# VectorE takes over the max subtraction in the last two passes of the attention loop, with the matching exp order

A Trainium2 kernel in raw Bass, reviewed for correctness before it was run.

## The reference

~~~python
import numpy as np
import jax
import jax.numpy as jnp
def _softmax(x, axis=-1):
    return jax.nn.softmax(x, axis=axis)
def _gelu(x):
    return jax.nn.gelu(x, approximate=True)
def _silu(x):
    return jax.nn.silu(x)
def _sigmoid(x):
    return jax.nn.sigmoid(x)
def _layernorm(x, axis=-1, eps=1e-05):
    m = jnp.mean(x, axis=axis, keepdims=True)
    v = jnp.var(x, axis=axis, keepdims=True)
    return (x - m) / jnp.sqrt(v + eps)
def _scatter_add(tgt, idx, src, axis=0):
    return tgt.at[idx].add(src)
def _segment_sum(src, seg, n):
    return jax.ops.segment_sum(src, seg, n)
kernel_name = 'mk_recurrent_d1_jaxref_r8_d548a4'
def setup_inputs(seed: int=0):
    np.random.seed(seed)
    _w = jnp.asarray
    def _L0_attn_setup():
        import jax, jax.numpy as jnp
        import numpy as np
        import math
        INPUT_WIDTH = 128
        KEY_WIDTH = 64
        VALUE_WIDTH = 64
        NUM_HEADS = 16
        key = jax.random.key(seed)
        k_x, k_q, k_k, k_v, k_p = jax.random.split(key, 5)
        n, s = (2, 256)
        scale = 1.0 / math.sqrt(INPUT_WIDTH)
        X = jax.random.normal(k_x, (n, s, INPUT_WIDTH), dtype=jnp.float32)
        Wq = jax.random.uniform(k_q, (INPUT_WIDTH, NUM_HEADS * KEY_WIDTH), jnp.float32, -scale, scale)
        Wk = jax.random.uniform(k_k, (INPUT_WIDTH, NUM_HEADS * KEY_WIDTH), jnp.float32, -scale, scale)
        Wv = jax.random.uniform(k_v, (INPUT_WIDTH, NUM_HEADS * VALUE_WIDTH), jnp.float32, -scale, scale)
        p_scale = 1.0 / math.sqrt(NUM_HEADS * VALUE_WIDTH)
        Wpost = jax.random.uniform(k_p, (NUM_HEADS * VALUE_WIDTH, INPUT_WIDTH), jnp.float32, -p_scale, p_scale)
        return {'X': X, 'Wq': Wq, 'Wk': Wk, 'Wv': Wv, 'Wpost': Wpost}
    _L0_attn_in = _L0_attn_setup()
    def _L0_ffn_setup():
        import jax, jax.numpy as jnp
        import numpy as np
        BLOCK_SIZE = 32
        FP6_E2M3_MAX = 7.5
        def _build_fp6_e2m3_grid():
            vals = set()
            for bits in range(64):
                s = bits >> 5 & 1
                e = bits >> 3 & 3
                m = bits & 7
                v = m / 8.0 if e == 0 else (1.0 + m / 8.0) * 2.0 ** (e - 1)
                vals.add(-v if s else v)
            return np.array(sorted(vals), dtype=np.float32)
        _GRID = jnp.asarray(_build_fp6_e2m3_grid())
        def _nearest_on_grid(x, grid):
            idx = jnp.clip(jnp.searchsorted(grid, x), 0, grid.shape[0] - 1)
            idx_lo = jnp.maximum(idx - 1, 0)
            v_hi = grid[idx]
            v_lo = grid[idx_lo]
            return jnp.where(jnp.abs(x - v_lo) <= jnp.abs(x - v_hi), v_lo, v_hi)
        def _mx_quantize(t, eps=1e-30):
            rows, K = t.shape
            blocks = t.reshape(rows, K // BLOCK_SIZE, BLOCK_SIZE)
            scales = jnp.maximum(jnp.max(jnp.abs(blocks), axis=-1) / FP6_E2M3_MAX, eps)
            q = _nearest_on_grid(blocks / scales[..., None], _GRID)
            return (q, scales)
        key = jax.random.key(seed)
        k1, k2, k3 = jax.random.split(key, 3)
        x = jax.random.normal(k1, (8, 1024, 128), dtype=jnp.float32)
        weight = jax.random.normal(k2, (128, 128), dtype=jnp.float32) * 0.02
        bias = jax.random.normal(k3, (128,), dtype=jnp.float32) * 0.02
        return {'x': x, 'weight': weight, 'bias': bias}
    _L0_ffn_in = _L0_ffn_setup()
    _d = {'L0_attn_X': _L0_attn_in['X'], 'L0_attn_Wq': _L0_attn_in['Wq'], 'L0_attn_Wk': _L0_attn_in['Wk'], 'L0_attn_Wv': _L0_attn_in['Wv'], 'L0_attn_Wpost': _L0_attn_in['Wpost'], 'L0_ffn_weight': _L0_ffn_in['weight'], 'L0_ffn_bias': _L0_ffn_in['bias']}
    _x0 = _d['L0_attn_X']
    _d['L0_attn_X'] = jax.random.normal(jax.random.fold_in(jax.random.key(seed), 1), (4, 1024, 128), dtype=_x0.dtype)
    del _x0
    return _d
def reference(L0_attn_X, L0_attn_Wq, L0_attn_Wk, L0_attn_Wv, L0_attn_Wpost, L0_ffn_weight, L0_ffn_bias):
    def _L0_attn_ref(X, Wq, Wk, Wv, Wpost):
        import jax, jax.numpy as jnp
        import numpy as np
        import math
        INPUT_WIDTH = 128
        KEY_WIDTH = 64
        VALUE_WIDTH = 64
        NUM_HEADS = 16
        n, s, _ = X.shape
        Q = (X @ Wq).reshape(n, s, NUM_HEADS, KEY_WIDTH)
        K = (X @ Wk).reshape(n, s, NUM_HEADS, KEY_WIDTH)
        V = (X @ Wv).reshape(n, s, NUM_HEADS, VALUE_WIDTH)
        inv_sqrt_d = 1.0 / math.sqrt(KEY_WIDTH)
        raw_attn = jnp.einsum('bshe,bthe->bsth', Q, K * inv_sqrt_d)
        attn = jax.nn.softmax(raw_attn, axis=2)
        A = jnp.einsum('bsth,bthe->bshe', attn, V).reshape(n, s, NUM_HEADS * VALUE_WIDTH)
        A = jax.nn.gelu(A, approximate=False)
        P = A @ Wpost
        return X + P
    def _L0_ffn_ref(x, weight, bias):
        import jax, jax.numpy as jnp
        import numpy as np
        BLOCK_SIZE = 32
        FP6_E2M3_MAX = 7.5
        def _build_fp6_e2m3_grid():
            vals = set()
            for bits in range(64):
                s = bits >> 5 & 1
                e = bits >> 3 & 3
                m = bits & 7
                v = m / 8.0 if e == 0 else (1.0 + m / 8.0) * 2.0 ** (e - 1)
                vals.add(-v if s else v)
            return np.array(sorted(vals), dtype=np.float32)
        _GRID = jnp.asarray(_build_fp6_e2m3_grid())
        def _nearest_on_grid(x, grid):
            idx = jnp.clip(jnp.searchsorted(grid, x), 0, grid.shape[0] - 1)
            idx_lo = jnp.maximum(idx - 1, 0)
            v_hi = grid[idx]
            v_lo = grid[idx_lo]
            return jnp.where(jnp.abs(x - v_lo) <= jnp.abs(x - v_hi), v_lo, v_hi)
        def _mx_quantize(t, eps=1e-30):
            rows, K = t.shape
            blocks = t.reshape(rows, K // BLOCK_SIZE, BLOCK_SIZE)
            scales = jnp.maximum(jnp.max(jnp.abs(blocks), axis=-1) / FP6_E2M3_MAX, eps)
            q = _nearest_on_grid(blocks / scales[..., None], _GRID)
            return (q, scales)
        batch_shape = x.shape[:-1]
        in_features = x.shape[-1]
        x2 = x.astype(jnp.float32).reshape(-1, in_features)
        w2 = weight.astype(jnp.float32)
        xq, xs = _mx_quantize(x2)
        wq, ws = _mx_quantize(w2)
        xd = (xq * xs[..., None]).reshape(x2.shape)
        wd = (wq * ws[..., None]).reshape(w2.shape)
        out = xd @ wd.T + bias
        return out.reshape(*batch_shape, -1)
    x = L0_attn_X
    xn = _layernorm(x, axis=-1)
    s = _L0_attn_ref(xn, L0_attn_Wq, L0_attn_Wk, L0_attn_Wv, L0_attn_Wpost)
    g = _silu(_L0_ffn_ref(xn, L0_ffn_weight, L0_ffn_bias))
    x = x + s * g
    return x
_drawn_inputs = setup_inputs
def setup_inputs(seed=0):
    import zlib
    import numpy as np
    out = dict(_drawn_inputs(seed))
    spreads = {}
    factors = {'L0_attn_Wq': 8.0,
     'L0_attn_Wk': 8.0,
     'L0_attn_Wv': 8.0,
     'L0_attn_Wpost': 8.0,
     'L0_ffn_bias': 5.649}
    for name, (base, spread) in spreads.items():
        noise = np.random.default_rng([zlib.crc32(name.encode()), seed]).standard_normal(out[name].shape)
        drawn = base * np.exp(spread * noise) if base else spread * noise
        out[name] = jnp.asarray(drawn.astype(out[name].dtype))
    for name, factor in factors.items():
        out[name] = (out[name] * factor).astype(out[name].dtype)
    return out
~~~

## The kernel before

This version passed the check below.

Parts that the change does not touch are left out, as marked.

~~~python
from contextlib import ExitStack
import concourse.bass as bass
from concourse import mybir
def gated_attention_kernel(nc, x, wq, wk, wv, wpost, ffn_w, ffn_b, ident_in, neg_eye_in, out):
    F32, F32R = mybir.dt.float32, mybir.dt.float32r
    ALU, ACT, AX = mybir.AluOpType, mybir.ActivationFunctionType, mybir.AxisListType
    P = 128
    B, S, D = x.shape
    HD = wq.shape[1]
    DH = 64
    HP = HD // (2 * DH)
    NP = B * HP
    NT = B * S // P
    KT = S // P
    HALF = 512
    NS = 2 * NP
    QT = HALF // P
    NB = S // P
    QBK = 4
    SQ = 32
    LN_EPS, Q_EPS, Q_MAX, QB = 1e-5, 1e-30, 7.5, 32
    max_d = nc.dram_tensor("max_scratch", (2 * (HALF // P), P // SQ, SQ), F32, kind="Internal").ap()
    sum_d = nc.dram_tensor("sum_scratch", (2, P // SQ, SQ, HALF // SQ), F32, kind="Internal").ap()
    inv_d = nc.dram_tensor("inv_scratch", (2, HALF), F32, kind="Internal").ap()
    att_d = nc.dram_tensor("att_scratch", (NP, P, S), F32, kind="Internal").ap()
    x_t = x.rearrange("b (t p) d -> p (b t) d", p=P)
    out_t = out.rearrange("b (t p) d -> p (b t) d", p=P)
    def extras(s, r):
        n, half = s // 2, s % 2
        before, behind = [], []
        if half == 0 and n + 1 < NP and r == 3:
            (before if s > 0 else behind).append(("v", n + 1, 0))
            if s > 0:
                behind.append(("v", n + 1, 1))
        if half == 1:
            if r == 0 and n > 0:
                before.append(("turn_x", n - 1))
                behind.append(("ffn", n - 1))
            if r == 0 and n == 0:
                before.append(("w",))
                behind.append(("v", 1, 1))
            turned_now = n % HP == HP - 2 and n // HP + 1 < B
            if r == 1 and turned_now:
                before.append(("x", n // HP + 1, 0))
            if r == 3 and turned_now:
                behind.append(("x", n // HP + 1, 1))
            if r == 1:
                behind.append(("quant", n))
            if s == NS - 1 and r == 3:
                before.append(("turn_x", n))
                behind.append(("ffn", n))
        return before, behind
    def among(s, r):
        n = s // 2
        if s == 0:
            return (("q", 1, 0), ("k", 1, 0), ("k", 1, 1), ("q", 1, 1))[r]
        if s % 2 == 0 and n + 1 < NP and r < 3:
            return (("k", n + 1, 0), ("k", n + 1, 1), ("q", n + 1, 1))[r]
        if s % 2 == 1 and n + 2 < NP and r == 3:
            return ("q", n + 2, 0)
    def fills(s, r):
        if s == 0:
            return [(1 + k // 8, k % 8) for k in range(3 * r, 3 * r + 3)]
        at = (s + 1, 2 * r + 4) if r < 2 else (s + 2, 2 * r - 4)
        return [(at[0], at[1] + i) for i in (0, 1)] if at[0] < NS else []
    FILLS = [("v", 0, 0), ("v", 0, 1)]
    for s in range(NS):
        for r in range(4):
            FILLS += [among(s, r)] if among(s, r) else []
            for part in extras(s, r):
                FILLS += part
    PROJECTED = [among(s, r) for s in range(NS) for r in range(4) if among(s, r)]
    number = {use: i for i, use in enumerate(FILLS)}
    fill_number = {use: i for i, use in enumerate(u for u in FILLS if u[0] != "quant")}
    BY_VECTOR = ((0, 2, 4, 6), (0, 6))
    def by_vector(s, j):
        return s > 0 and j in BY_VECTOR[s % 2 if s < NS - 1 else 0]
    def order(s):
        return [j ^ 1 if by_vector(s, j - j % 2) else j for j in range(KT)]
    def exps_until(s, j):
        return KT * s + order(s).index(j) + 1
    def subtractions_until(s, j):
        done = sum(by_vector(e, i) for e in range(s) for i in range(KT))
        return done + sum(by_vector(s, i) for i in range(j + 1))
    own = [slice(0, DH), slice(DH, P)]
    halves = (slice(0, HALF), slice(HALF, S))
    with ExitStack() as ctx:
        sb = lambda n, s, d=F32: ctx.enter_context(nc.sbuf_tensor(n, s, d))
        sem = lambda n: ctx.enter_context(nc.semaphore(n))
        w_v = sb("w_v", [P, HD])
        xT = sb("xTs", [P, S])
        with ExitStack() as rounded:
            sbr = lambda n, s: rounded.enter_context(nc.sbuf_tensor(n, s, F32R))
            q_hi, q_lo = ([sbr(f"{n}{z}", [P, S]) for z in (0, 1)] for n in ("q_hi", "q_lo"))
            k_hi, k_lo = ([sbr(f"{n}{z}", [P, S]) for z in (0, 1)] for n in ("k_hi", "k_lo"))
            max_rows = [sbr(f"max_rows{z}", [P, HALF]) for z in (0, 1)]
            xT_hi, xT_lo = sbr("xT_hi", [P, S]), sbr("xT_lo", [P, S])
            wq_hi, wq_lo, wk_hi, wk_lo = (sbr(f"w{n}", [P, HD]) for n in ("q_hi", "q_lo", "k_hi", "k_lo"))
        q_hi_back, q_lo_back, k_hi_back = ([sb(f"{n}_back{z}", [P, S]) for z in (0, 1)] for n in ("q_hi", "q_lo", "k_hi"))
        k_lo_back = [sb(f"k_lo_back{z}", [P, S]) for z in (0, 1)]
        rows_back = [sb(f"rows_back{z}", [P, HALF]) for z in (0, 1)]
        split_back = [sb(f"split_back{k}", [P, S]) for k in range(6)]
        maxima, turned = sb("maxima", [P, SQ], F32R), sb("turned", [P, SQ])
        ones_r, minus_r = sb("ones_r", [P, P], F32R), sb("minus_r", [P, P], F32R)
        vals = [sb(f"vals{z}", [P, KT, P]) for z in (0, 1)]
        probs = [sb(f"probs{k}", [P, 2, HALF]) for k in range(KT)]
        prob_sum = [sb(f"prob_sum{z}", [P, 2, HALF]) for z in (0, 1)]
        with ExitStack() as early:
            first_rows = early.enter_context(nc.sbuf_tensor("first_rows", [P, HALF], F32R))
        raw = [sb(f"raw{z}", [P, HALF]) for z in (1, 0)][::-1]
        max_rep = [sb(f"max_rep{z}", [P, 2, HALF]) for z in (0, 1)]
        group_sums, sums = sb("group_sums", [P, 2 * HALF // SQ]), sb("sums", [P, P // SQ, 2 * HALF // P])
        sums_flat = sb("sums_flat", [P, 2 * HALF // P])
        inv = [sb(f"inv_sum{z}", [P, HALF]) for z in (0, 1)]
        att = [sb(f"att{k}", [P, S]) for k in range(HP)]
        w_q, w_k = att[HP - 2], att[HP - 1]
        half_maxes = sb("half_maxes", [P, 2, QT, 2])
        ident = sb("ident2", [P, P])
        neg_eye = sb("neg_eye", [P, QT])
        x_in = sb("x_in", [P, NB, D])
        xn = [sb(f"xn{b}", [P, NB, D]) for b in range(B)]
        stats = sb("stats", [P, 6, B, NB])
        small = sb("small", [P, 3])
        eps, spare, exponent = (small[:, k:k + 1] for k in range(3))
        quant = [sb(f"quant{z}", [P, D]) for z in (0, 1)]
        tmp = [sb(f"quant_tmp{k}", [P, D]) for k in (0, 1)]
        blk_max, blk_inv = sb("blk_max", [P, NT + 1, QBK]), sb("blk_inv", [P, NT + 1, QBK])
        ffn_wT = sb("ffn_wT", [P, D])
        quant_T = sb("quant_T", [P, D])
        bias = sb("bias", [P, D])
        gate = sb("gate", [P, NT, D])
        ffn_in, ffn_wq = gate[:, NT - 1, :], gate[:, NT - 2, :]
        maxes = gate[:, NT - 3, :].rearrange("p (h t) -> p h t", h=2)
        flat = lambda a: a[:, :, :].rearrange("p a b -> p (a b)")
        back = [flat(x_in), xT[:, :]] + [split_back[k][:, :] for k in range(6)]
        back += [
                q_hi_back[0][:, :], q_lo_back[0][:, :], k_hi_back[0][:, :], k_lo_back[0][:, :],
                flat(vals[0]), q_hi_back[1][:, :], q_lo_back[1][:, :], k_hi_back[1][:, :]]
        back += [flat(max_rep[0]), flat(prob_sum[0])] + [flat(probs[k]) for k in range(KT - 2)]
        home = back + [att[k][:, :] for k in range(HP)]
        wp = w_v[:, :].rearrange("p (h d) -> p h d", d=D)
        x_back = [rows_back[0][:, :], rows_back[1][:, :], k_lo_back[1][:, 0:HALF], k_lo_back[1][:, HALF:S], raw[0][:, :], inv[0][:, :], raw[1][:, :], inv[1][:, :]]
        TC = HALF // P
        NC = NT // TC
        pieces = [(c, 0, TC) for c in range(NC - 1)] + [(NC - 1, 0, TC // 2), (NC - 1, TC // 2, TC // 2)]
        lies_in = lambda c, t0: acc[:, :] if t0 > 0 else scores[c // 2 % 2][:, c % 2, :]
        scores = [ctx.enter_context(nc.psum_tensor(f"scores{u}", [P, 2, HALF], F32)) for u in (0, 1)]
        acc = ctx.enter_context(nc.psum_tensor("acc", [P, HALF], F32))
        peaks = ctx.enter_context(nc.psum_tensor("peaks", [P, 2, HALF], F32))
        extra = ctx.enter_context(nc.psum_tensor("extra", [P, HALF], F32))
        x_loaded, ident_loaded, consts_loaded = sem("x_loaded"), sem("ident_loaded"), sem("consts_loaded")
        ffn_w_loaded = sem("ffn_w_loaded")
        w0_loaded, w_loaded = sem("w0_loaded"), sem("w_loaded")
        x0_loaded = [sem(f"x0_loaded{k}") for k in (0, 1)]
        summed, means_ready, squared, centred = sem("summed"), sem("means_ready"), sem("squared"), sem("centred")
        var_summed, var_ready, root_ready = sem("var_summed"), sem("var_ready"), sem("root_ready")
        inverse_ready, refined, xn_ready = sem("inverse_ready"), sem("refined"), sem("xn_ready")
        block_maxima, block_scales, block_inverses = sem("block_maxima"), sem("block_scales"), sem("block_inverses")
        xT_ready = sem("xT_ready")
        blocks_step, unscaled, quant_step, w_quantised = sem("blocks_step"), sem("unscaled"), sem("quant_step"), sem("w_quantised")
        att_loaded = [sem(f"att_loaded{k}") for k in range(NP - HP)]
        x_loaded_back = [sem(f"x_loaded_back{c}") for c in range(NC)]
        wp_loaded, gated, gelu_done = sem("wp_loaded"), sem("gated"), sem("gelu_done")
        post_done, post_read, gated_rows, rest_ready, result_done, written = (sem(k) for k in ("post_done", "post_read", "gated_rows", "rest_ready", "result_done", "written"))
        consts_set = sem("consts_set")
        first_filled, rows_spread = sem("first_filled"), sem("rows_spread")
        extra_filled, extra_read = sem("extra_filled"), sem("extra_read")
        peaks_filled, peaks_read = sem("peaks_filled"), sem("peaks_read")
        peaks_copied, copied_reduced = sem("peaks_copied"), sem("copied_reduced")
        maxima_ready, maxima_turned = sem("maxima_ready"), sem("maxima_turned")
        max_stored, max_loaded, rep_loaded = sem("max_stored"), sem("max_loaded"), sem("rep_loaded")
        subtracted = sem("subtracted")
        group_summed = sem("group_summed")
        sums_stored, sums_loaded = sem("sums_stored"), sem("sums_loaded")
        combined, flat_inverted = sem("combined"), sem("flat_inverted")
        inv_stored, inv_loaded = sem("inv_stored"), sem("inv_loaded")
        highs_ready, lows_ready = sem("highs_ready"), sem("lows_ready")
        x_rounded, w_rounded, first_split = sem("x_rounded"), sem("w_rounded"), sem("first_split")
        x_split, half_projected = sem("x_split"), sem("half_projected")
        scores_ready, probs_ready, probs_summed = sem("scores_ready"), sem("probs_ready"), sem("probs_summed")
        pv_done, acc_read = sem("pv_done"), sem("acc_read")
        normalised = sem("normalised")
        stored = [sem(f"stored{k}") for k in range(HP)]
        block = ctx.enter_context(nc.Block())
        N_SET = 8
        N_WARM = 18
        first = {("x", 0, 0): scores[0][:, 0, :], ("q", 0, 0): acc[:, :], ("k", 0, 0): extra[:, :],
                 ("x", 0, 1): scores[0][:, 1, :], ("q", 0, 1): scores[1][:, 0, :], ("k", 0, 1): scores[1][:, 1, :],
                 ("turn", 0): acc[:, :]}
        FIRST = list(first)
        FIRST_PEAKS = (0, 2, 4, 6, 1, 3, 5, 7)
        parts = [(0, 0, NB // 2), (0, NB // 2, NB // 2)] + [(b, 0, NB) for b in range(1, B)]
        def part_of(b, k):
            return k if b == 0 else b + 1
        def high_number(use):
            name, n, half = use
            return 4 * n + 1 + ([("q", 0), ("k", 0), ("q", 1), ("k", 1)] if n == 0 else [("q", 0), ("k", 0), ("k", 1), ("q", 1)]).index((name, half))
        def above(eng, s, value):
            if value > 0:
                eng.wait_ge(s, value)
        def is_filled(eng, use):
            if use in first:
                eng.wait_ge(first_filled, FIRST.index(use) + 1)
            else:
                eng.wait_ge(extra_filled, fill_number[use] + 1)
        def bank(use):
            return first.get(use, extra[:, :])
        def is_read(eng, use):
            eng.wait_ge(extra_read, number[use] + 1)
        @block.sync
        def _(sp):
# ... lines 212 to 241 left out
            def load_maxima(s):
                sp.wait_ge(max_stored, 16 * (P // SQ) * s)
                above(sp, scores_ready, KT * (s - 1))
                for h in (0, 1):
                    sp.dma_start(max_rows[s % 2][h * DH:h * DH + 1, :].bitcast(F32),
                                 max_d[h * QT:(h + 1) * QT, :, :].rearrange("(a t) g q -> a (t g q)", a=1)).then_inc(max_loaded, 16)
                if not any(by_vector(s, j) for j in range(KT)):
                    return
                above(sp, subtracted, subtractions_until(s - 2, KT - 1))
                sp.dma_start(max_rep[s % 2][:, :, :].rearrange("p h q -> p (h q)"),
                             max_d.rearrange("(a c) g q -> a (c g q)", a=1).broadcast_to([P, 2 * HALF])).then_inc(rep_loaded, 16)
# ... lines 253 to 293 left out
            sp.dma_start(wp, wpost.rearrange("(h p) d -> p h d", p=P)).then_inc(wp_loaded, 16)
            sp.wait_ge(scores_ready, KT * (NS - 2))
            sp.wait_ge(pv_done, KT * (NS - 2))
            load_att(HP)
            store_sums(NS - 2)
# ... lines 299 to 304 left out
            load_att(HP + 4)
            sp.wait_ge(scores_ready, KT * NS)
            for c in (0, 1):
                load_x_back(c)
            for p in range(HP + 5, 2 * HP):
                load_att(p)
            sp.wait_ge(subtracted, subtractions_until(NS - 2, KT - 1))
            sp.wait_ge(group_summed, NS - 1)
            for p in range(2 * HP, 2 * HP + 2):
                load_att(p)
            sp.wait_ge(pv_done, KT * NS)
            sp.wait_ge(probs_summed, 7 * (NS - 1) + 3)
            for p in range(2 * HP + 2, 2 * HP + 6):
# ... lines 318 to 334 left out
        def _(pe):
# ... lines 336 to 338 left out
            def fill(use):
                if use in first:
                    return first[use], first_filled
                above(pe, extra_read, number[use])
                return extra[:, :], extra_filled
            def has_xT(b, half):
                if b == 0:
# ... lines 346 to 358 left out
            def projected(use, h, i):
# ... lines 360 to 362 left out
                left, right = ((w_hi, xT_hi), (w_hi, xT_lo), (w_lo, xT_hi))[i]
                return mm(extra[:, :], left[own[h], at:at + P], right[own[h], halves[half]],
                          start=(h == 0 and i == 0), stop=(h == 1 and i == 2), tile_position=row[h])
            def project_v(use, tiles=range(QT)):
# ... lines 367 to 432 left out
            def peaked(s, f, h):
                z, t, keys = (s // 2) % 2, (s % 2) * QT + f // 2, halves[f % 2]
                return mm(peaks[:, h, :], q_hi[z][own[h], t * P:(t + 1) * P], k_hi[z][own[h], keys],
                          start=True, stop=True, tile_position=row[h])
            def peak(s, f):
# ... lines 438 to 440 left out
            def scored(s, j, h, i):
                z, qs, ks = (s // 2) % 2, halves[s % 2], slice(j * P, (j + 1) * P)
                w = scores[j % 2]
                if i < 3:
                    left, right = ((k_hi, q_hi), (k_hi, q_lo), (k_lo, q_hi))[i]
                    return mm(w[:, h, :], left[z][own[h], ks], right[z][own[h], qs], start=(i == 0),
                              stop=(i == 2 and by_vector(s, j)), tile_position=row[h])
                if s == 0 and j == 0:
                    pe.wait_ge(rows_spread, 1)
                elif s > 0:
                    pe.wait_ge(max_loaded, 32 * s)
                sign, rows = (minus_r, max_rows[s % 2]) if s > 0 else (ones_r, first_rows)
                return mm(w[:, h, :], sign[own[h], :], rows[own[h], :], start=False, stop=True, tile_position=row[h])
            def score(s, j, use=None, at=None):
                if j == 0 and s == 0:
# ... lines 456 to 458 left out
                elif j == 0 and s > 1:
                    is_read(pe, ("kq"[s % 2], s // 2, 1))
                last_s, last_j = (s, j - 2) if j > 1 else (s - 1, KT - 2 + j)
                if last_s >= 0 and by_vector(last_s, last_j):
                    pe.wait_ge(subtracted, subtractions_until(last_s, last_j))
                elif last_s >= 0:
                    pe.wait_ge(probs_ready, exps_until(last_s, last_j))
                if use is None:
                    for i in range(3 if by_vector(s, j) else 4):
                        for h in (0, 1):
                            last = scored(s, j, h, i)
# ... lines 470 to 492 left out
            def weigh(s, k):
# ... lines 494 to 498 left out
                for h in (0, 1):
                    last = mm(acc[own[h], :], vals[(s // 2) % 2][:, j, own[h]], probs[j][:, h, :],
                              start=(k == 0), stop=(k == KT - 1), tile_position=col[h])
                last.then_inc(pv_done, 1)
            def first_peak(i):
# ... lines 504 to 569 left out
            pe.wait_ge(wp_loaded, 16)
            pe.wait_ge(probs_ready, KT * NS)
            for p in range(HP):
                pe.wait_ge(gelu_done, p + 1)
# ... lines 574 to 585 left out
        def _(act):
# ... lines 587 to 662 left out
            def exps(s, k):
                j = order(s)[k]
                if by_vector(s, j):
                    act.wait_ge(subtracted, subtractions_until(s, j))
                    src = probs[j]
# ... lines 668 to 695 left out
            for s in range(NS):
# ... lines 697 to 700 left out
                for r in range(4):
# ... lines 702 to 706 left out
                    if n + 2 < NP and half == 1 and r == 3 and gates_now:
                        high(("q", n + 2, 0))
                    if not by_vector(s, 2 * r):
                        exps(s, 2 * r + 1)
                    if half == 0 and among(s, r):
                        high(among(s, r))
                    if ahead and half == 0 and r == 3 and n > 0:
                        copy_v(("v", n + 1, 0))
                    if n + 2 < NP and half == 1 and r == 3 and not gates_now:
                        high(("q", n + 2, 0))
                    if half == 1 and r == 0 and n > 0:
# ... lines 718 to 726 left out
                    if half == 0 and r == 0 and n % HP == HP - 1 and later < B:
                        round_xT(("x", later, 1))
                    if by_vector(s, 2 * r):
                        exps(s, 2 * r + 1)
                    if r == 0 and s > 0:
# ... lines 732 to 760 left out
        def _(pool):
# ... lines 762 to 800 left out
            for s in range(NS):
                later = s // 2 // HP + 1
                for j in range(1, KT):
                    if s == 0 and j == 7:
                        floor_blocks(0)
# ... lines 806 to 819 left out
            def rest(c):
                return xn[c // 2][:, c % 2 * TC:(c % 2 + 1) * TC, :]
            def gate_rows(c):
                pool.wait_ge(gated, c // 2 + 1)
# ... lines 824 to 839 left out
        def _(dve):
# ... lines 841 to 886 left out
            def quantise(before, part, src, dst, q, g, tile, done_sem):
                blocked = lambda a: a.rearrange("p (c q) -> p c q", q=QB)
                spread = lambda a: a[:, tile, :].unsqueeze(2).broadcast_to([P, QBK, QB])
                word = lambda a: a.bitcast(mybir.dt.int32)
                done = [before + (0, 3, 6, 8)[part] + (part > 0 and src is not None)]
                def step(ins):
                    ins.then_inc(quant_step, 1)
                    done[0] = done[0] + 1
                    dve.wait_ge(quant_step, done[0])
                h, f = (t[:, :] for t in tmp)
                BIG = 1.5 * 2.0 ** 24
                if part == 0:
                    if src is not None:
                        step(v.tensor_tensor(blocked(q), blocked(src), spread(blk_inv), ALU.mult))
                    step(v.tensor_tensor(word(g), word(q), word(exponent[:, :]).broadcast_to([P, D]), ALU.bitwise_and))
                    step(v.tensor_scalar(h, g, 1.0, 0.0625, ALU.max, ALU.mult))
                    step(v.scalar_tensor_tensor(g, h, BIG, q, ALU.mult, ALU.add))
                elif part == 1:
                    step(v.scalar_tensor_tensor(f, h, -BIG, g, ALU.mult, ALU.add))
                    step(v.tensor_tensor(q, q, f, ALU.subtract))
                    step(v.tensor_tensor(q, q, h, ALU.add))
                elif part == 2:
                    step(v.scalar_tensor_tensor(q, q, 0.0, h, ALU.is_le, ALU.mult))
                    step(v.scalar_tensor_tensor(g, q, -2.0, f, ALU.mult, ALU.add))
                else:
                    v.tensor_tensor(blocked(dst), blocked(g), spread(blk_max), ALU.mult).then_inc(done_sem, 1)
            def quantise_tile(t, part):
                if part == 0:
                    dve.wait_ge(unscaled, t + 1)
                quantise(9 + 8 * t, part, None, quant[t % 2][:, :], extra[:, 2 * P:3 * P], extra[:, 3 * P:4 * P],
                         t, extra_read)
            def gate_argument(t):
                is_filled(dve, ("ffn", t))
                v.tensor_tensor(gate[:, t, :], extra[:, 0:D], bias[:, :], ALU.add).then_inc(extra_read, 1)
            def low(use):
                name, n, half = use
                z, cols = n % 2, halves[half]
                dve.wait_ge(highs_ready, high_number(use))
                hi, lo = (q_hi, q_lo) if name == "q" else (k_hi, k_lo)
                v.tensor_tensor(lo[z][:, cols], bank(use), hi[z][:, cols], ALU.subtract
                                ).then_inc(lows_ready if use in first else extra_read, 1)
            def low_x(use):
                _, b, half = use
                dve.wait_ge(x_rounded, 2 * b + half + 1)
                v.tensor_tensor(xT_lo[:, halves[half]], xT[:, halves[half]], xT_hi[:, halves[half]], ALU.subtract).then_inc(x_split, 1)
            def reduce_copied(r, s, f):
                dve.wait_ge(peaks_copied, r + 1)
                if (s, f) == (2, 0):
                    dve.wait_ge(maxima_ready, 2)
                v.tensor_reduce(half_maxes[:, :, f // 2, f % 2], att[0][:, :].rearrange("p (h k) -> p h k", h=2), AX.X, ALU.max
                                ).then_inc(copied_reduced, 1)
            def reduce_peaks(s, f):
                dve.wait_ge(peaks_filled, 8 * s + f + 1)
                if f == 0:
                    dve.wait_ge(maxima_ready, s)
                v.tensor_reduce(half_maxes[:, :, f // 2, f % 2], peaks[:, :, :], AX.X, ALU.max).then_inc(peaks_read, 1)
            def join_maxima(s):
                dve.wait_ge(peaks_read, 8 * s + 8 - (0, 3)[s] if s < 2 else 8 * s + 4)
                if s > 0:
                    dve.wait_ge(copied_reduced, min(2 + s, 4))
                joined = maxes[:, :, 0:QT] if s == 0 else maxima[:, 0:2 * QT].rearrange("p (h t) -> p h t", h=2)
                v.tensor_reduce(joined, half_maxes[:, :, :, :], AX.X, ALU.max).then_inc(maxima_ready, 1)
            def turn_squares(s):
                dve.wait_ge(maxima_ready, s + 1)
                above(dve, max_stored, 16 * (s - 1))
                v.transpose(turned[:, :], maxima[:, :].bitcast(F32)).then_inc(maxima_turned, 1)
            def spread_first_rows():
                is_filled(dve, ("turn", 0))
                v.tensor_tensor(first_rows[:, :].rearrange("r (k p) -> r k p", k=QT),
                                acc[:, 0:P].unsqueeze(1).broadcast_to([P, QT, P]),
                                neg_eye[:, :].unsqueeze(2).broadcast_to([P, QT, P]), ALU.mult).then_inc(rows_spread, 1)
            def first_reduce(i):
                f = FIRST_PEAKS[i]
                dve.wait_ge(peaks_filled, i + 1)
                v.tensor_reduce(half_maxes[:, :, f // 2, f % 2], (peaks if i % 2 == 0 else scores[0])[:, :, :], AX.X, ALU.max
                                ).then_inc(peaks_read, 1)
            def subtract_maxima(s, j):
                if not any(by_vector(s, i) for i in range(j)):
                    dve.wait_ge(rep_loaded, 16 * s)
                dve.wait_ge(scores_ready, 8 * s + j + 1)
                before = order(s - 1).index(j)
                dve.wait_ge(pv_done, 8 * (s - 1) + before + 1)
                dve.wait_ge(probs_summed, 7 * (s - 1) + max(1, before))
                v.tensor_tensor(probs[j][:, :, :], scores[j % 2][:, :, :], max_rep[s % 2][:, :, :], ALU.subtract).then_inc(subtracted, 1)
            def fold_sums(s):
                dve.wait_ge(probs_summed, 7 * s + 7)
                above(dve, sums_stored, 16 * s)
                v.tensor_reduce(group_sums[:, :], prob_sum[s % 2][:, :, :].rearrange("p h (b i) -> p (h b) i", i=SQ), AX.X, ALU.add,
                                apply_transpose=True).then_inc(group_summed, 1)
            def invert_sums(s):
                dve.wait_ge(sums_loaded, 32 * (s + 1))
                above(dve, inv_stored, 16 * s)
                v.tensor_reduce(sums_flat[:, :], sums[:, :, :].rearrange("p g c -> p c g"), AX.X, ALU.add).then_inc(combined, 1)
                dve.wait_ge(combined, s + 1)
                v.reciprocal(sums_flat[:, :], sums_flat[:, :]).then_inc(flat_inverted, 1)
            for p in (0, 1):
                sum_rows(p)
            for p in (0, 1):
                centre_first(p)
            def quantise_w(part):
                quantise(0, part, ffn_in, ffn_wq, ffn_wT[:, :], quant_T[:, :], NT, w_quantised)
            dve.wait_ge(consts_set, N_SET)
            sum_squares(0)
            blocks_w()
            invert_root(0)
            sum_squares(1)
            scale_first(0)
            invert_root(1)
            quantise_w(0)
            scale_first(1)
            for part in range(1, 4):
                quantise_w(part)
            low(("q", 0, 0))
            low(("k", 0, 0))
            for i in range(8):
                first_reduce(i)
            join_maxima(0)
            low(("q", 0, 1))
            dve.wait_ge(consts_loaded, 32)
            spread_first_rows()
            low(("k", 0, 1))
            for s in range(NS):
                n, half = s // 2, s % 2
                ahead, later = n + 1 < NP, n // HP + 1
                for r in range(4):
                    todo = fills(s, r)
                    if half == 1 and r == 3:
                        quantise_tile(n, 3)
                    for at in todo[:1]:
                        if s > 0:
                            reduce_peaks(*at)
                    if by_vector(s, 2 * r):
                        subtract_maxima(s, 2 * r)
                    if half == 1 and r == 1 and n > 0:
                        gate_argument(n - 1)
                    if half == 1 and r == 2:
                        quantise_tile(n, 1)
                    for at in todo[1:2]:
                        reduce_peaks(*at)
                    if s == 0:
                        reduce_copied(r, *todo[0])
                    if r == (1 if s > 0 else 2) and s + 1 < NS:
                        join_maxima(s + 1)
                    if r == 1 and s > 1 and (half == 1 or False or s == NS - 2):
                        invert_sums(s - 2)
                    turns_x = n % HP == HP - 2 and later < B
                    for at in todo[2:]:
                        reduce_peaks(*at)
                    if half == 0 and among(s, r):
                        low(among(s, r))
                    if n + 2 < NP and half == 1 and r == 3:
                        low(("q", n + 2, 0))
                    if r == (1 if s > 0 else 2) and s + 1 < NS:
                        turn_squares(s + 1)
                    if r == 0 and half == 0 and s > 1 and not False and s < NS - 2:
                        invert_sums(s - 2)
                    if half == 0 and r == 0 and n % HP == HP - 1 and later < B:
                        low_x(("x", later, 1))
                    if half == 1 and r in (1, 2):
                        quantise_tile(n, 2 * r - 2)
                    if half == 1 and r == 2 and turns_x:
                        low_x(("x", later, 0))
                    if s > 0 and (half, r) in ((0, 3), (1, 0) if s < NS - 1 else (1, 2)):
                        fold_sums(s - 1)
                    if r == 3 and s == NS - 1:
                        invert_sums(NS - 2)
                    if s == 0 and r == 3:
                        block_max(0)
                    if s == 1 and r == 0:
                        block_inverse(0)
                    if later < B:
                        if half == 0 and r == 3 and n % HP == 2:
                            sum_rows(part_of(later, 0))
                        if half == 0 and r == 2 and n % HP == 3:
                            sum_squares(part_of(later, 0))
                        if half == 1 and r == 0 and n % HP == 3:
                            invert_root(part_of(later, 0))
                        if half == 0 and r == 3 and n % HP == 4:
                            block_max(later)
                        if half == 0 and r == 3 and n % HP == 5:
                            block_inverse(later)
            def result(i):
                c, t0, nt = pieces[i]
                b, half = c // 2, c % 2
                ts = slice(half * TC + t0, half * TC + t0 + nt)
                gates = gate[:, b * NB + half * TC + t0:b * NB + half * TC + t0 + nt, :]
                dve.wait_ge(post_done, i + 1)
                dve.wait_ge(gated_rows, c + 1)
                v.tensor_tensor(gates, lies_in(c, t0)[:, 0:nt * D].rearrange("p (t d) -> p t d", d=D), gates, ALU.mult).then_inc(post_read, 1)
                dve.wait_ge(post_read, i + 1)
                dve.wait_ge(rest_ready, c + 1)
                v.tensor_tensor(xn[b][:, ts, :], xn[b][:, ts, :], gates, ALU.add).then_inc(result_done, 1)
            gate_argument(NP - 1)
            fold_sums(NS - 1)
            invert_sums(NS - 1)
            for i in range(len(pieces)):
                result(i)
_INS = ["L0_attn_X", "L0_attn_Wq", "L0_attn_Wk", "L0_attn_Wv", "L0_attn_Wpost", "L0_ffn_weight", "L0_ffn_bias"]
def kernel(**inputs):
    import numpy as np
    import concourse.bacc as bacc
    from concourse.bass_utils import run_bass_kernel_spmd
    nc = bacc.Bacc("TRN2", target_bir_lowering=False, num_devices=1)
    arrays, args = {}, []
    def add(name, a):
        arrays[name] = a
        args.append(nc.dram_tensor(name, a.shape, mybir.dt.from_np(a.dtype), kind="ExternalInput").ap())
    for name in _INS:
        add(f"in_{name}", np.ascontiguousarray(inputs[name]))
    add("identity", np.eye(128, dtype=np.float32))
    add("neg_identity", -np.tile(np.eye(64, 4, dtype=np.float32), (2, 1)))
    out = nc.dram_tensor("out_dram", inputs["L0_attn_X"].shape, mybir.dt.float32, kind="ExternalOutput").ap()
    gated_attention_kernel(nc, *args, out)
    r = run_bass_kernel_spmd(nc, [arrays], core_ids=[0])
    return r.results[0]["out_dram"]
~~~

## The change

In the last pass and the second half of the pass before it, no peak fills are left for VectorE to reduce, so it has spare time. The change gives it the max subtraction for every key tile there. TensorE then skips the fourth accumulating matmul, which adds the negated row maxima, for those tiles. Where both tiles of a pair are subtracted by VectorE, the exp order returns to natural, and all counts follow from `by_vector` and `order`.

~~~diff
--- before.py
+++ after.py
@@ -71,13 +71,15 @@
                 FILLS += part
     PROJECTED = [among(s, r) for s in range(NS) for r in range(4) if among(s, r)]
     number = {use: i for i, use in enumerate(FILLS)}
     fill_number = {use: i for i, use in enumerate(u for u in FILLS if u[0] != "quant")}
+    def no_fills(s, j):
+        return s == NS - 1 or s == NS - 2 and j > 3
     BY_VECTOR = ((0, 2, 4, 6), (0, 6))
     def by_vector(s, j):
-        return s > 0 and j in BY_VECTOR[s % 2 if s < NS - 1 else 0]
+        return s > 0 and (no_fills(s, j) or j in BY_VECTOR[s % 2])
     def order(s):
-        return [j ^ 1 if by_vector(s, j - j % 2) else j for j in range(KT)]
+        return [j ^ 1 if by_vector(s, j - j % 2) and not by_vector(s, j | 1) else j for j in range(KT)]
     def exps_until(s, j):
         return KT * s + order(s).index(j) + 1
     def subtractions_until(s, j):
         done = sum(by_vector(e, i) for e in range(s) for i in range(KT))
@@ -1016,8 +1018,10 @@
                         if s > 0:
                             reduce_peaks(*at)
                     if by_vector(s, 2 * r):
                         subtract_maxima(s, 2 * r)
+                    if by_vector(s, 2 * r + 1):
+                        subtract_maxima(s, 2 * r + 1)
                     if half == 1 and r == 1 and n > 0:
                         gate_argument(n - 1)
                     if half == 1 and r == 2:
                         quantise_tile(n, 1)
~~~

## The check

The check is the build for the chip, then a run in the instruction-level simulator with its race detector on. The run must end, and the outputs must be finite and agree with the reference within bounds. The ways it can end:

A. it passes
B. a data race: two accesses to the same memory (SBUF, PSUM or DRAM) that nothing orders, a PSUM bank conflict among them
C. a semaphore race: a wait that different increments can meet, or an increment or clear that is not ordered with a wait and can change what the wait sees
D. deadlock or hang: instructions wait on each other for ever, whether the build finds the cycle, the simulator stops, or the run times out
E. NaN or inf turns up in an output or on the way
F. wrong values: finite, but they differ from the reference by more than the check allows
G. a read of memory that was never written or still holds another tile's data, or an access out of bounds
H. the build refuses the kernel: no space, an operand or instruction that the hardware rules do not allow, or a check of the builder such as low-precision accumulation
I. the chip stops the program with an error

## The review, before the run

Constants: NP = 32, NS = 64, KT = 8. `no_fills` holds for s = 63 (all j) and s = 62 (j = 4..7). The `by_vector` set in pass 62 becomes {0,2,4,5,6,7}, and in pass 63 all eight. `order(62)` = [1,0,3,2,4,5,6,7] and `order(63)` is natural.

**Counts on `subtracted`.** Passes 1..61 give 31·2 + 30·4 = 182, pass 62 brings it to 188 and pass 63 to 196. VectorE issues 2r and then 2r+1, so subtractions ascend in j as `subtractions_until` assumes. Safe.

**Score banks.** `score(s, j)` waits for j-2 through `subtracted` or `exps_until`. `score(63,0)` and `score(63,1)` wait for subtractions (62,6) and (62,7). `exps_until(62,3)` is 8·62+3, which matches the order. Safe.

**`probs[j]` reuse.** `subtract_maxima` waits on `pv_done` and `probs_summed` at `order(s-1).index(j)`. The largest wait per pair in pass 63 is the level the old even subtraction already needed: index 1, 3, 5, 7. ScalarE's exp follows through `subtracted`. Safe.

**Deadlock.** The new VectorE block is on `scores_ready` for 2r+1. In the old order the first exp of each vector pair was the odd tile, so `score(s,2r+1)` already had to precede `weigh(s,2r)` and the ScalarE work behind it. No peak fill or projection remains in these slots. `gate_argument(30)` and parts 0 to 2 of quantise step 31 sit after both subtractions of their slot and only need earlier work. The hidden TensorE loop leaves some doubt.

**Accumulation group.** The loop runs three products, and `stop=(i == 2 and by_vector(s, j))` closes the group. Safe.

**Numerics.** The same maxima are subtracted, in plain fp32. The two routes were already mixed inside one pass.

**`max_rep`.** Its reload waits `subtractions_until(s - 2, KT - 1)`, and the tail load over `max_rep[0]` waits `subtractions_until(NS - 2, KT - 1)` = 188. Both are recomputed. Safe.

**`max_rows`, the least trusted place.** `load_maxima(63)` still issues two DMAs into `max_rows[1]`, rows 0 and 64, which raise `max_loaded` to 32·63 = 2016. The visible waiter is in `scored`: `pe.wait_ge(max_loaded, 32 * s)`, reached only for i == 3, that is, for tiles not taken by VectorE. Before the change, tile 1 of pass 63 reached it. Now no tile does, and the last wait is 32·62 = 1984, in pass 62.

That wait also protected the tail. `rows_back[1]` occupies the bytes of `max_rows[1]`: the `rounded` stack is closed and the `*_back` tensors are allocated in the same order and sizes. `x_back[1]` is `rows_back[1][:, :]`. SP does `sp.wait_ge(scores_ready, KT * NS)` and then `load_x_back(1)`, which rewrites all of it.

Formerly `scores_ready` = 512 implied that TensorE had seen `max_loaded` = 2016. Now it implies only `rep_loaded` ≥ 16·63, through `subtracted`. That semaphore belongs to a third DMA, into `max_rep`.

The Trainium skill, page "DMA: Bandwidth & Descriptors", says that DMAs on one queue are not ordered in completion, and that only the full count of a DMA's increment means its data landed. So it is doubtful that `rep_loaded` covers the row loads, even though they share the SP queue. The kernel's separate semaphores for each `att_loaded` and `x_loaded_back` load fit that model.

The row loads and the x reload are therefore two unordered writes to rows 0 and 64 of one buffer, if `rep_loaded` does not cover the row loads. The later reader of that x chunk would then be unordered with the row loads too. In simulated time the row loads probably finish a pass earlier, so values should be right and only the race detector would object. It would stay silent if it treats a queue as FIFO, or if the hidden body of `load_x_back` waits on `max_loaded`.

Chances: A 27%, B 60%, C 3%, D 5%, E 1%, F 2%, G 1%, H 1%, I 0%.

Forecast: B

## The result

The version failed with a semaphore race.

~~~text
SemaphoreRace: The program ends on core 0 but no engine of the core is ordered after these semaphore increments. Wait for each on core 0 before the program ends (a plain Pool drain also waits for Pool's own DMAs):
  semaphore $179 max_loaded: SP (I-1780) (incremented it to 2000), SP (I-1781) (incremented it to 2016)
~~~

## The repair

A later version passed the same check. Against the failing version:

~~~diff
--- before.py
+++ after.py
@@ -238,19 +238,19 @@
             def store_maxima(s):
                 sp.wait_ge(maxima_turned, s)
                 above(sp, max_loaded, 32 * (s - 1))
                 above(sp, rep_loaded, 16 * (s - 1))
                 for g in range(P // SQ):
                     sp.dma_start(max_d[:, g, :], turned[g * SQ:g * SQ + 2 * QT, :]).then_inc(max_stored, 16)
             def load_maxima(s):
                 sp.wait_ge(max_stored, 16 * (P // SQ) * s)
                 above(sp, scores_ready, KT * (s - 1))
-                for h in (0, 1):
+                for h in (0, 1) if not all(by_vector(s, j) for j in range(KT)) else ():
                     sp.dma_start(max_rows[s % 2][h * DH:h * DH + 1, :].bitcast(F32),
                                  max_d[h * QT:(h + 1) * QT, :, :].rearrange("(a t) g q -> a (t g q)", a=1)).then_inc(max_loaded, 16)
                 if not any(by_vector(s, j) for j in range(KT)):
                     return
                 above(sp, subtracted, subtractions_until(s - 2, KT - 1))
                 sp.dma_start(max_rep[s % 2][:, :, :].rearrange("p h q -> p (h q)"),
                              max_d.rearrange("(a c) g q -> a (c g q)", a=1).broadcast_to([P, 2 * HALF])).then_inc(rep_loaded, 16)
             def store_sums(s):
                 sp.wait_ge(group_summed, s + 1)
~~~

## Why

**The constants.** HD = 1024 gives HP = 8, B = 4 gives NP = 32, and so NS = 64 passes, numbered 0 to 63. KT = 8.

**What the change removed.** `by_vector(s, j)` now holds for every j when s = 63, because `no_fills` returns true for `s == NS - 1`. TensorE runs `for i in range(3 if by_vector(s, j) else 4):`, so pass 63 never reaches `scored` with i = 3. Two things sit on that path: the matmul that reads `max_rows[s % 2]`, and `pe.wait_ge(max_loaded, 32 * s)`. For s = 63 both are gone. In the version before, the odd tiles of pass 63 still took that path and waited for 32·63 = 2016.

**What the change left.** The failing `load_maxima(s)` issues its two row loads whenever it is called. Each ends in `.then_inc(max_loaded, 16)`, so a pass adds 32. After pass 62 the semaphore stands at 32·62 = 1984. The two loads for pass 63 take it to 2000 and 2016, the two values in the tool's message.

**Who still waits.**
- TensorE's highest wait is 1984, in pass 62, where tiles 1 and 3 are not taken by VectorE.
- SP's `above(sp, max_loaded, 32 * (s - 1))` in `store_maxima`, printed with the repair, also reaches only 1984 for s = 63. A wait for 2016 there would need a pass 64.
- VectorE waits for `rep_loaded` at 16·63 before its first subtraction in pass 63. That is the semaphore of a different DMA, issued after the row loads. The tool's message shows that it does not count as an order after their increments.

So two DMAs raise a semaphore, nothing is ordered after either increment, and the program ends. Pass 63 itself reads nothing from these rows: it needs only `max_rep`.

**The repair.** One line changes:

`for h in (0, 1) if not all(by_vector(s, j) for j in range(KT)) else ():`

The `all(...)` is true only for s = 63. Pass 62 keeps its row loads, as it must, since two of its tiles, 1 and 3, still need the rows. The total of `max_loaded` is now 1984, which TensorE waits for. Every remaining wait, at 32·s for s up to 62 and at 32·(s-1) for s up to 63, can still be met. The `max_rep` load stays, because `any(...)` is true for pass 63.

This is a cure. The removed transfers had no reader left, so the fault goes with its cause. A final SP wait for 2016 would also order the increments, but would keep two useless loads (not run). The rest of the diff is unchanged context. The changes to `order`, the new `subtract_maxima` call and the recomputed counts play no part in the failure, and they passed with the repair.

**What is not settled.** `rows_back[1]` appears to occupy the bytes of `max_rows[1]`, and the tail reloads x into it. The increments of pass 63's row loads had no wait before that reload either, since the message says that no engine is ordered after them. The run reported the semaphore and no data race. Whether the checker would also have reported the overlap is not shown. The repair removes that overlap too.

## On a chip

Harm is unlikely, and no chip run is shown. The Trainium skill, page "DMA: Bandwidth & Descriptors", says that transfers on one queue are not ordered in completion. By the code the row loads are issued before the x reload, because `scores_ready` at 512 depends on a subtraction that waits for the later `rep_loaded` transfer, so a late landing is improbable.

## The review in hindsight

The review found the cause exactly: "Now no tile does, and the last wait is 32·62 = 1984". It then chose B and gave C 3%.

The step that went wrong is "The row loads and the x reload are therefore two unordered writes". It went from the orphaned increments straight to the memory they might collide with. It never asked whether increments that nothing waits for are a fault in themselves. The list of outcomes names a semaphore race, and the review's own numbers, 2016 raised against 1984 awaited, point to that with no assumption about aliasing. The data race needed two more assumptions: that the allocator reuses the freed bytes, and that the checker treats the two loads as unordered.

The doubt it listed about `load_x_back` is closed by the message: nothing was ordered after 2016. The message also shows that the later `rep_loaded` did not order these increments, but not how the data race check treats two writes on one queue. The other sections (`subtracted`, score banks, `probs`, `max_rep`) stood, since the repaired version passed with those parts unchanged.

## What to carry to other kernels

When a change drops a consumer in some trips, look for the producer that fed it and for the wait that went with it. Compare the final value of each semaphore with the highest value that any engine waits for. If the total is higher, this race detector can reject the program even when every needed value arrives. A wait on a later transfer's semaphore may not stand in for it, so prefer removing the transfer that no longer has a reader.
